# A change to a kernel

A Trainium2 kernel in raw Bass. Each change is traced through the code before it is run; then its result is given, and at the end why.

## The inputs

From the reference program:

~~~python
kernel_name = 'mk_conv_attn_hybrid_d2_conv_nchw128_r4_2dc75a'
~~~

The reference program's inputs, by name, type and shape:

~~~text
x: float32 [4, 32, 16, 16]
L0_conv_W_fc: float32 [32, 32]
L0_conv_b_fc: float32 [32]
L0_conv_gamma: float32 [32]
L0_conv_beta: float32 [32]
L1_ffn_sigma: float32 [16]
L1_ffn_phi: float32 [1024, 16]
L1_ffn_M_u: float32 [4, 3, 32, 32]
L1_ffn_M_phi_plus: float32 [4, 16, 32, 32]
L1_ffn_M_phi_minus: float32 [4, 16, 32, 32]
L1_ffn_log_weights: float32 [4]
L1_ffn_gumbel: float32 [4]
~~~

## The kernel

This version passes the check below. Parts that the changes do not touch are left out, as marked.

~~~python
from contextlib import ExitStack
import numpy as np
import concourse.bass as bass
from concourse import mybir
ALU = mybir.AluOpType
ACT = mybir.ActivationFunctionType
F32 = mybir.dt.float32
F16 = mybir.dt.float16
I32 = mybir.dt.int32
AX_X = mybir.AxisListType.X
B, C, T = 4, 32, 256
P = B * C
HT = T // 2
NX = 4
K = 16
NTAU = 3
PH = P // C
PA = P // C
NM = T // PH
NS = NM // PA
NG = 4
EG = C // NG
PAD = PH
BN_EPS = 1e-5
GN_EPS = 1e-5
LN_EPS = 1e-5
RADIUS2 = 16.0 ** 2
USCALE = 256.0
PTOP = 2.0 ** 15
TINY = 1e-15
IDENT, CENTER, SAME_C, REP_K = (n * P for n in range(4))
SIGN = 4 * P
COL32 = SIGN + 2
BMASK = COL32 + B
NCONST = BMASK + B * 6
P_BIAS, P_GAMMA, P_BETA, P_SIGMA, P_LOGW, P_GUMBEL = 0, 1, 2, 3, 4, 4 + NX
P_EXPERT = P_GUMBEL + NX
P_RANK = P_EXPERT + NX
P_LENS = P_RANK + NX
P_WT = P_LENS + NX
NSMALL = P_WT + P
WARM_START, WARM_SILU, WARM_STD, WARM_Z, WARM_XM, WARM_LAST = 10, 2, 2, 1, 1, 1
def stu_hybrid_kernel(nc, x, consts, small, mfilt, phi, mu, out):
    with ExitStack() as ctx:
        def sb(name, shape, dt=F32):
            return ctx.enter_context(nc.sbuf_tensor(name, shape, dt))
        sems = {}
        def sem(name):
            if name not in sems:
                sems[name] = ctx.enter_context(nc.semaphore("s_" + name))
            return sems[name]
        bank = [ctx.enter_context(nc.psum_tensor(f"bank{i}", [P, 512], F32)) for i in range(4)]
        quad = ctx.enter_context(nc.psum_tensor("quad", [P, 4, 512], F32))
        chainA, chainB, gbank = bank[0], bank[1], (bank[2][:, :], bank[3][:, :])
        x_sb = sb("x_sb", [P, T])
        cst = sb("cst", [P, NCONST])
        ident16 = sb("ident16", [P, P], F16)
        sml = sb("sml", [P, NSMALL])
        m_sb = sb("m_sb", [P, C * C])
        junk = sb("junk", [P, C * C])
        phi_sb = sb("phi_sb", [P, T])
# ... lines 62 to 69 left out
        busy = sb("busy", [P, 1], F16)
        spare = sb("spare", [P, 8])
        tpos = sb("tpos", [P, T])
        maskp = sb("maskp", [P, T])
        eps = sb("eps", [P, 4])
        lg = sb("lg", [P, 6 * NX])
        tiny = sb("tiny", [P, 32])
        wsum = sb("wsum", [P, 2, NX])
        rw = sb("rw", [P, P])
# ... lines 79 to 84 left out
        hsq = sb("hsq", [P, T])
        thr = sb("thr", [P, 2, B])
        hb = sb("hb", [P, T])
        hgraph = sb("hgraph", [P, B, 2, T])
        deg = sb("deg", [P, 2, B])
        rdeg = sb("rdeg", [P, 2, B])
        rdegc = sb("rdegc", [P, T])
        xe = sb("xe", [P, 2, P])
        edgec = sb("edgec", [P, T])
        edget = sb("edget", [P, 2, B, C])
        conv = sb("conv", [P, T])
        cm = sb("cm", [P, T])
        bnst = sb("bnst", [P, B, 6])
        y = sb("y", [P, T])
# ... lines 99 to 117 left out
        res = sb("res", [P, T])
        ident = cst[:, IDENT:IDENT + P]
        logits, expl, soft, ranked, wts, onehot = (lg[:, n * NX:(n + 1) * NX] for n in range(6))
        (lmax, lsum, smax, ws, sig, sc_m, isc, p2_m, phimax, lrec, bnd, fmax, rowm, mul1, q1, bp, wsc, scm,
         length) = (tiny[:, n:n + 1] for n in range(19))
        mean, var, gstd, grstd = (st[:, n:n + 1] for n in range(4))
        bnaff = sb("bnaff", [P, 7])
        bvar, brstd, ba2, gamma2, beta2 = (bnaff[:, n + 2:n + 3] for n in range(5))
        power = sb("power", [P, 1])
        rs6 = sb("rs6", [P, 6])
        cs6 = sb("cs6", [P, 6])
        block = ctx.enter_context(nc.Block())
        mixbank = (gbank[0], chainB[:, :])
        edgebank = chainB[:, 0:T].rearrange("p (h b c) -> p h b c", h=2, b=B)
        gacc = tuple(acc.rearrange("p (s e a) -> p s e a", e=EG, a=PA)
                     for acc in (gbank[0], gbank[1], chainB[:, :], gbank[0]))
        backbank = (chainB, chainA)
        @block.sync
        def _(sp):
            sp.dma_start(x_sb[:, :], x).then_inc(sem("x_in"), 16)
            sp.dma_start(phi_sb[:, :], phi).then_inc(sem("phi_in"), 16)
            sp.dma_start(m_sb[:, :], mfilt).then_inc(sem("m_in"), 16)
            sp.dma_start(cst[:, :], consts).then_inc(sem("const_in"), 16)
            sp.dma_start(mu_sb[:, :, :], mu.rearrange("p (i f) -> p i f", i=NX)).then_inc(sem("mu_in"), 16)
            for half in range(2):
                t = slice(HT * half, HT * half + HT)
                sp.wait_ge(sem("res"), half + 1)
                sp.dma_start(out[:, t], res[:, t]).then_inc(sem("out"), 16)
            sp.wait_ge(sem("out"), 32)
        @block.gpsimd
        def _(pool):
            step = [0]
            def link(ins):
                step[0] += 1
                ins.then_inc(sem("pool_step"), 1)
                pool.wait_ge(sem("pool_step"), step[0])
            pool.memset(neghalf[:, :], -0.5).then_inc(sem("half"), 1)
            link(pool.memset(maskhalf[:, :], 0.0))
            for b in range(B):
                pool.memset(maskhalf[32 * b:32 * b + 32, b:b + 1], -0.5).then_inc(sem("half"), 1)
            pool.wait_ge(sem("half"), 1 + B)
            pool.memset(u2[:, :, 0:PAD], 0.0).then_inc(sem("zero"), 1)
            pool.memset(ones32[:, :], 1.0).then_inc(sem("ones"), 1)
            pool.iota(tpos[:, :], [[1, T]], base=0, channel_multiplier=0,
                      allow_small_or_imprecise_dtypes=True).then_inc(sem("tpos"), 1)
            pool.memset(power[:, :], -0.5).then_inc(sem("power"), 1)
            pool.wait_ge(sem("small_in"), 16)
            pool.wait_ge(sem("h"), 1)
            pool.tensor_scalar(hb[:, :], h[:, :], sml[:, P_BIAS:P_BIAS + 1], 0.0, ALU.add, ALU.add)\
                .then_inc(sem("hb"), 1)
            pool.wait_ge(sem("phi_in"), 16)
            pool.wait_ge(sem("const_in"), 16)
            pool.tensor_tensor(phis[:, :].rearrange("p (m s) -> p m s", s=2),
                               phi_sb[:, :].rearrange("p (m s) -> p m s", s=2),
                               cst[:, SIGN:SIGN + 2].unsqueeze(1).broadcast_to([P, HT, 2]), ALU.mult)\
                .then_inc(sem("phis"), 1)
            pool.wait_ge(sem("mu_in"), 16)
            pool.wait_ge(sem("wts"), 1)
            link(pool.tensor_tensor(mumix[:, :, :], mu_sb[:, :, :], wts.unsqueeze(2).broadcast_to([P, NX, C]),
                                    ALU.mult))
# ... lines 178 to 181 left out
            pool.tensor_tensor(brstd, bvar, power[:, :], ALU.pow).then_inc(sem("bn_rstd"), 1)
            pool.wait_ge(sem("scale_m"), 2)
            link(pool.tensor_scalar(mtap[:, :], mtap[:, :], scm, 0.0, ALU.mult, ALU.add))
            pool.wait_ge(sem("tpos"), 1)
            pool.wait_ge(sem("length"), 1)
            pool.tensor_scalar(maskp[:, :], tpos[:, :], length, isc, ALU.is_lt, ALU.mult).then_inc(sem("mask"), 1)
            for q in range(NG):
                pool.wait_ge(sem(f"g_low{q}"), 1)
# ... lines 190 to 194 left out
        def _(act):
            act.dma_start(sml[:, 0:P_WT], small[:, 0:P_WT]).then_inc(sem("small_in"), 16)
            act.dma_start(sml[:, P_WT:NSMALL], small[:, P_WT:NSMALL]).then_inc(sem("weight_in"), 16)
            loads = []
            def tables(func):
                loads.append(func)
                act.activation(spare[:, len(loads) - 1:len(loads)], eps[:, 0:1], func)
            def g_high(q):
                act.wait_ge(sem(f"g_psum{q}"), PH)
                act.activation(gh[:, :, EG * q:EG * q + EG, :], gacc[q], ACT.Copy).then_inc(sem(f"g_high{q}"), 1)
            act.wait_ge(sem("eps"), 1)
            tables(ACT.Sqrt)
            act.wait_ge(sem("gn_mv"), 1)
            act.activation(gstd, var, ACT.Sqrt, bias=eps[:, 0:1]).then_inc(sem("gn_std"), 1)
            act.wait_ge(sem("h"), 1)
            act.activation(hq[:, 0, :], h[:, :], ACT.Square).then_inc(sem("hsq_high"), 1)
            act.activation(hsq[:, :], h[:, :], ACT.Square).then_inc(sem("hsq"), 1)
            act.wait_ge(sem("small_in"), 16)
            act.activation(sig, sml[:, P_SIGMA:P_SIGMA + 1], ACT.Sqrt).then_inc(sem("sig"), 1)
            act.wait_ge(sem("sig"), 1)
            act.activation(sig, sig, ACT.Sqrt).then_inc(sem("sig"), 1)
            act.wait_ge(sem("logits"), 1)
            act.activation(expl, ranked, ACT.Exp, accum_out=lsum).then_inc(sem("expl"), 1)
            act.wait_ge(sem("xe_psum"), 1)
            act.activation(xe[:, :, :], gbank[1][:, 0:2 * P].rearrange("p (h f) -> p h f", h=2), ACT.Copy)\
               .then_inc(sem("xe"), 1)
            act.wait_ge(sem("m_in"), 16)
            act.activation(junk[:, :], m_sb[:, :], ACT.Abs, accum_out=rowm).then_inc(sem("rowm"), 1)
            def edge_rows(b):
                r = slice(32 * b, 32 * b + 32)
                act.wait_ge(sem("edge_psum"), b + 1)
                act.activation(edgec[r, :], chainA[r, 0:T], ACT.Copy).then_inc(sem("edgec"), 1)
            edge_rows(0)
            act.wait_ge(sem("mu_in"), 16)
            act.wait_ge(sem("rowm"), 1)
            act.activation(junk[:, 0:NX * C], mu_sb[:, :, :].rearrange("p i f -> p (i f)"), ACT.Abs, accum_out=mul1)\
               .then_inc(sem("rowm"), 1)
            edge_rows(1)
            act.wait_ge(sem("const_in"), 16)
            act.activation(ident16[:, :], ident, ACT.Copy).then_inc(sem("ident16"), 1)
            edge_rows(2)
            edge_rows(3)
            act.wait_ge(sem("rdegc_psum"), B)
            act.activation(rdegc[:, :], gbank[1][:, 0:T], ACT.Copy).then_inc(sem("rdegc"), 1)
            for n in range(2):
                act.wait_ge(sem("mix_psum"), n + 1)
                act.activation(mst[:, 16 * n:16 * n + 16, :], mixbank[n].rearrange("p (e d) -> p e d", d=C),
                               ACT.Copy).then_inc(sem("mst"), 1)
            act.wait_ge(sem("halves"), 1)
            act.wait_ge(sem("cm"), 1)
            act.activation(th[:, :], cm[:, :], ACT.Tanh, scale=ba2, bias=beta2).then_inc(sem("th"), 1)
            tables(ACT.Sqrt)
            act.wait_ge(sem("xm_psum"), 1)
            act.activation(sq[:, :], quad[:, 0, 0:T], ACT.Square).then_inc(sem("sq"), 1)
            act.wait_ge(sem("var_psum"), 1)
            act.activation(std[:, :], chainA[:, T:T + 2 * B], ACT.Sqrt, bias=eps[:, 2:3]).then_inc(sem("std"), 1)
            tables(ACT.Exp)
            g_high(0)
# ... lines 253 to 276 left out
        def _(pe):
            def keep_busy(dst, count):
                for _ in range(count):
                    pe.matmul(dst, busy[:, 0:1].broadcast_to([P, P]), busy[:, 0:1].broadcast_to([P, 512]),
                              start=True, stop=True)
            def turn(dst, src, signal):
                for n in range(2):
                    mm = pe.transpose(dst[:, n * P:(n + 1) * P], src[:, n * P:(n + 1) * P], ident)
                mm.then_inc(sem(signal), 1)
            def turn_rows(dst, rows, signal, halves=(0, 1)):
                for n in halves:
                    for b in range(B):
                        mm = pe.matmul(dst[32 * b:32 * b + 32, n * P:(n + 1) * P],
                                       rows[:, n * B + b:n * B + b + 1].broadcast_to([P, C]), ident,
                                       start=True, stop=True)
                        if n == halves[-1]:
                            mm.then_inc(sem(signal), 1)
            def taps(pair):
                for e in range(EG):
                    for n in pair:
                        r = slice(32 * n, 32 * n + 32)
                        for q in range(PH):
                            mm = pe.matmul(gacc[n][32 * q:32 * q + 32, :, e, :],
                                           mst[r, EG * n + e, :], phis[r, q:T:PH], start=True, stop=True)
                            if e == EG - 1:
                                mm.then_inc(sem(f"g_psum{n}"), 1)
            def mix(n):
                pe.matmul(mixbank[n], rw[:, :], m_sb[:, 512 * n:512 * n + 512], start=True, stop=True)\
                  .then_inc(sem("mix_psum"), 1)
            pe.wait_ge(sem("busy"), 1)
# ... lines 307 to 313 left out
            pe.wait_ge(sem("half"), 1 + B)
            pe.wait_ge(sem("hsq_high"), 1)
            pe.wait_ge(sem("hsq_low"), 1)
            for n in range(2):
                for part in range(2):
                    mm = pe.matmul(gbank[0][:, n * B:(n + 1) * B], hq[:, part, n * HT:(n + 1) * HT],
                                   maskhalf[:, :], start=(part == 0), stop=(part == 1))
            mm.then_inc(sem("sqi_psum"), 1)
            for b in range(B):
                r = slice(32 * b, 32 * b + 32)
                for part in range(2):
                    mm = pe.matmul(quad[:, b, :], neghalf[r, :],
                                   hq[r, part, :].unsqueeze(1).broadcast_to([32, 2, T]),
                                   start=False, stop=(part == 1), skip_group_check=True)
                mm.then_inc(sem(f"gram{b}"), 1)
            pe.wait_ge(sem("weight_in"), 16)
            for n in range(2):
                mm = pe.matmul(gbank[1][:, n * P:(n + 1) * P], h[:, n * HT:(n + 1) * HT], sml[:, P_WT:P_WT + P],
                               start=True, stop=True)
            mm.then_inc(sem("xe_psum"), 1)
            def edge_sums(b, n):
                pe.wait_ge(sem("compare"), 2 * b + n + 1)
                mm = pe.matmul(chainA[32 * b:32 * b + 32, 0:T], xe[:, n, 32 * b:32 * b + 32], hgraph[:, b, n, :],
                               start=(n == 0), stop=(n == 1))
                if n == 1:
                    mm.then_inc(sem("edge_psum"), 1)
            def turn_edges(b, dst):
                r = slice(32 * b, 32 * b + 32)
                pe.wait_ge(sem("edgec"), b + 1)
                if b:
                    pe.wait_ge(sem("edget_psum"), b)
                for n in range(2):
                    mm = pe.matmul(dst[:, n, :], edgec[r, n * P:(n + 1) * P],
                                   cst[r, IDENT + 32 * b:IDENT + 32 * b + 32], start=True, stop=True)
                mm.then_inc(sem("edget_psum"), 1)
            pe.wait_ge(sem("xe"), 1)
            pe.wait_ge(sem("const_in"), 16)
            edge_sums(0, 0)
            edge_sums(0, 1)
            edge_sums(1, 0)
            for b in range(1, B):
                edge_sums(b, 1)
                turn_edges(b - 1, edgebank[:, :, b - 1, :])
                if b < B - 1:
                    edge_sums(b + 1, 0)
            pe.wait_ge(sem("rdeg"), 1)
            turn_rows(gbank[1], rdeg[:, :, :].rearrange("p h b -> p (h b)"), "rdegc_psum")
            turn_edges(B - 1, quad[:, 1, 0:2 * C].rearrange("p (h c) -> p h c", h=2))
            pe.wait_ge(sem("ones"), 1)
            pe.wait_ge(sem("bp"), 1)
            pe.matmul(gbank[0][:, 2 * B:2 * B + 1], ones32[:, :], bp, start=True, stop=True)\
              .then_inc(sem("bound_psum"), 1)
            pe.wait_ge(sem("edget"), 2)
            for n in range(2):
                for b in range(B):
                    mm = pe.matmul(quad[32 * b:32 * b + 32, 0, 0:T], edget[:, n, b, :], hgraph[:, b, n, :],
                                   start=(n == 0), stop=(n == 1))
                    if n == 1:
                        mm.then_inc(sem("vert_psum"), 1)
            pe.wait_ge(sem("m_in"), 16)
            pe.wait_ge(sem("rw"), 1)
            mix(0)
            mix(1)
            pe.wait_ge(sem("bnst"), 1)
            pe.matmul(chainA[:, 0:B * 6], cst[:, SAME_C:SAME_C + P], bnst[:, :, :].rearrange("p b s -> p (b s)"),
                      start=True, stop=True).then_inc(sem("bn_psum"), 1)
            pe.wait_ge(sem("phis"), 1)
            pe.wait_ge(sem("mst"), 1)
            pe.wait_ge(sem("rdegc"), 1)
            taps((0, 1))
            pe.wait_ge(sem("vert"), 1)
            pe.matmul(quad[:, 0, 0:T], cst[:, CENTER:CENTER + P], x_sb[:, :], start=True, stop=False)
            keep_busy(quad[:, 2, :], WARM_SILU)
            pe.wait_ge(sem("silu"), 1)
            pe.matmul(quad[:, 0, 0:T], cst[:, CENTER:CENTER + P], silu[:, :], start=False, stop=True)\
              .then_inc(sem("xm_psum"), 1)
            def variance(n_th):
                pe.wait_ge(sem("sq"), n_th)
                for n in range(2):
                    mm = pe.matmul(chainA[:, T + n * B:T + (n + 1) * B], sq[:, n * P:(n + 1) * P],
                                   cst[:, COL32:COL32 + B], start=True, stop=True)
                mm.then_inc(sem("var_psum"), 1)
            keep_busy(quad[:, 2, :], WARM_XM)
            variance(1)
# ... lines 398 to 437 left out
            def to_phases(part, b, dst):
                for q in range(PH):
                    pe.matmul(dst[32 * q:32 * q + 32, :], ident16[:, 32 * b:32 * b + 32],
                              u2[:, part, PAD - q:PAD - q + T], start=True, stop=True).then_inc(sem(f"v_psum{b}"), 1)
            def convolve(half, g, part, steps, first=False, last=False):
                acc = gbank[half].rearrange("p (b t) -> p b t", b=B)
                for s in steps:
                    begin = HT * half - PH * PA * s
                    lag = max(0, -begin)
                    mm = pe.matmul(acc[:, :, lag:HT], g[:, s, :, :].rearrange("p e a -> p (e a)"),
                                   v2[:, part, :, begin + lag:begin + HT],
                                   start=(first and s == steps[0]), stop=(last and s == steps[-1]),
                                   skip_group_check=True)
                if last:
                    mm.then_inc(sem("stu_psum"), 1)
            def steps(half, zero_last=False):
                order = list(range(NS // 2 * (half + 1)))
                return order[1:] + order[:1] if zero_last else order
            pe.wait_ge(sem("ident16"), 1)
# ... lines 457 to 493 left out
        def _(dve):
            step = [0]
            def mark(ins):
                step[0] += 1
                ins.then_inc(sem("dve_step"), 1)
            def settle():
                dve.wait_ge(sem("dve_step"), step[0])
            def link(ins):
                mark(ins)
                settle()
            def g_high(q):
                dve.wait_ge(sem(f"g_psum{q}"), PH)
                dve.tensor_copy(gh[:, :, EG * q:EG * q + EG, :], gacc[q])\
                   .then_inc(sem(f"g_high{q}"), 1)
            def g_low(q):
                part = slice(EG * q, EG * q + EG)
                dve.wait_ge(sem(f"g_high{q}"), 1)
                dve.tensor_tensor(gl[:, :, part, :], gacc[q], gh[:, :, part, :], ALU.subtract)\
                   .then_inc(sem(f"g_low{q}"), 1)
            dve.memset(busy[:, :], 1.0).then_inc(sem("busy"), 1)
            for n, v in enumerate((GN_EPS, BN_EPS, LN_EPS, LN_EPS * USCALE ** -2)):
                ins = dve.memset(eps[:, n:n + 1], v)
# ... lines 516 to 523 left out
            settle()
            dve.tensor_scalar(h[:, :], x_sb[:, :], mean, grstd, ALU.subtract, ALU.mult).then_inc(sem("h"), 1)
            mark(dve.reduce_max(lmax, logits, AX_X))
            dve.wait_ge(sem("h"), 1)
            settle()
            dve.tensor_scalar(ranked, logits, lmax, None, ALU.subtract).then_inc(sem("logits"), 1)
            dve.wait_ge(sem("hsq"), 1)
            dve.wait_ge(sem("hsq_high"), 1)
            dve.tensor_tensor(hq[:, 1, :], hsq[:, :], hq[:, 0, :], ALU.subtract).then_inc(sem("hsq_low"), 1)
            dve.wait_ge(sem("phi_in"), 16)
            mark(dve.tensor_reduce(phimax, phi_sb[:, :], AX_X, ALU.max, apply_absolute_value=True))
            dve.wait_ge(sem("sqi_psum"), 1)
            dve.tensor_scalar(thr[:, :, :].rearrange("p h b -> p (h b)"), gbank[0][:, 0:2 * B], -1.0, -RADIUS2 / 2,
                              ALU.mult, ALU.add).then_inc(sem("thr"), 1)
            def compare(b, n):
                dve.wait_ge(sem(f"gram{b}"), 1)
                dve.tensor_scalar(hgraph[:, b, n, :], quad[:, b, n * T:(n + 1) * T], thr[:, n, b:b + 1],
                                  0.0, ALU.is_gt, ALU.add, accum_out=deg[:, n, b:b + 1]).then_inc(sem("compare"), 1)
            def edges_scaled(first, last, turned):
                dve.tensor_tensor(edget[:, :, first:last, :], turned,
                                  rdeg[:, :, first:last].unsqueeze(3).broadcast_to([P, 2, last - first, C]), ALU.mult)\
                   .then_inc(sem("edget"), 1)
            dve.wait_ge(sem("thr"), 1)
            compare(0, 0)
            dve.wait_ge(sem("expl"), 1)
            mark(dve.reciprocal(lrec, lsum))
            compare(0, 1)
            settle()
            mark(dve.tensor_scalar(soft, expl, lrec, None, ALU.mult))
            compare(1, 0)
            settle()
            mark(dve.reduce_max(smax, soft, AX_X))
            compare(1, 1)
            settle()
            mark(dve.scalar_tensor_tensor(out=ranked, in0=soft, scalar=smax, in1=sml[:, P_RANK:P_RANK + NX],
                                          op0=ALU.is_equal, op1=ALU.mult))
            compare(2, 0)
            settle()
            mark(dve.reduce_max(fmax, ranked, AX_X))
            compare(2, 1)
            settle()
            mark(dve.scalar_tensor_tensor(out=wts, in0=ranked, scalar=fmax, in1=soft,
                                          op0=ALU.is_equal, op1=ALU.subtract))
            compare(3, 0)
            settle()
            dve.tensor_tensor(wts, wts, soft, ALU.add).then_inc(sem("wts"), 1)
            compare(3, 1)
            dve.wait_ge(sem("wts"), 1)
            dve.wait_ge(sem("sig"), 2)
            mark(dve.scalar_tensor_tensor(out=wsum[:, 0, :], in0=wts, scalar=sig, in1=sml[:, P_EXPERT:P_EXPERT + NX],
                                          op0=ALU.mult, op1=ALU.mult, accum_out=ws))
            dve.wait_ge(sem("compare"), 2 * B)
            dve.reciprocal(rdeg[:, :, :], deg[:, :, :]).then_inc(sem("rdeg"), 1)
            settle()
            mark(dve.tensor_tensor(q1, ws, phimax, ALU.mult))
            dve.wait_ge(sem("rdeg"), 1)
            dve.wait_ge(sem("edget_psum"), B - 1)
            edges_scaled(0, B - 1, edgebank[:, :, 0:B - 1, :])
            settle()
            dve.wait_ge(sem("rowm"), 2)
            dve.scalar_tensor_tensor(out=bp, in0=rowm, scalar=q1, in1=mul1, op0=ALU.mult, op1=ALU.add)\
               .then_inc(sem("bp"), 1)
            mark(dve.tensor_scalar(onehot, ranked, fmax, None, ALU.is_equal))
            mark(dve.tensor_scalar(gamma2, sml[:, P_GAMMA:P_GAMMA + 1], 0.5, None, ALU.mult))
            mark(dve.tensor_scalar(beta2, sml[:, P_BETA:P_BETA + 1], 0.5, None, ALU.mult))
            dve.wait_ge(sem("edget_psum"), B)
            edges_scaled(B - 1, B, quad[:, 1, 0:2 * C].rearrange("p (h b c) -> p h b c", h=2, b=1))
            dve.wait_ge(sem("bound_psum"), 1)
            link(dve.tensor_scalar(bnd, gbank[0][:, 2 * B:2 * B + 1], TINY, None, ALU.max))
            link(dve.tensor_scalar(p2_m.bitcast(I32), bnd.bitcast(I32), 0x7F800000, None, ALU.bitwise_and))
            link(dve.reciprocal(sc_m, p2_m))
            link(dve.scalar_tensor_tensor(out=wsc, in0=sc_m, scalar=PTOP / 2, in1=ws, op0=ALU.mult, op1=ALU.mult))
            dve.wait_ge(sem("const_in"), 16)
            dve.tensor_scalar(rw[:, :], cst[:, REP_K:REP_K + P], wsc, None, ALU.mult).then_inc(sem("rw"), 1)
            dve.wait_ge(sem("vert_psum"), B)
            dve.wait_ge(sem("rdegc"), 1)
            dve.tensor_tensor(conv[:, :], quad[:, 0, 0:T], rdegc[:, :], ALU.mult).then_inc(sem("vert"), 1)
            dve.wait_ge(sem("vert"), 1)
            dve.wait_ge(sem("hb"), 1)
            link(dve.tensor_tensor(conv[:, :], conv[:, :], hb[:, :], ALU.add))
            link(dve.bn_stats(cs6[:, :], conv[:, :]))
            dve.tensor_tensor(bnst[:, :, :], cst[:, BMASK:BMASK + B * 6].rearrange("p (b s) -> p b s", b=B),
                              cs6[:, :].unsqueeze(1).broadcast_to([P, B, 6]), ALU.mult).then_inc(sem("bnst"), 1)
            dve.scalar_tensor_tensor(out=wsum[:, 1, :], in0=onehot, scalar=1.0, in1=sml[:, P_LENS:P_LENS + NX],
                                     op0=ALU.mult, op1=ALU.mult, accum_out=length).then_inc(sem("length"), 1)
            dve.wait_ge(sem("bn_psum"), 1)
            dve.bn_aggr(bnaff[:, 0:2], chainA[:, 0:B * 6]).then_inc(sem("bn_mv"), 1)
            dve.wait_ge(sem("bn_mv"), 1)
            dve.tensor_scalar(bvar, bnaff[:, 1:2], BN_EPS, None, ALU.add).then_inc(sem("bn_var"), 1)
            dve.tensor_scalar(cm[:, :], conv[:, :], bnaff[:, 0:1], None, ALU.subtract).then_inc(sem("cm"), 1)
            dve.wait_ge(sem("bn_rstd"), 1)
            settle()
            dve.tensor_tensor(ba2, brstd, gamma2, ALU.mult).then_inc(sem("halves"), 1)
            dve.wait_ge(sem("halves"), 1)
            dve.wait_ge(sem("cm"), 1)
            dve.tensor_scalar(y[:, :], cm[:, :], ba2, beta2, ALU.mult, ALU.add).then_inc(sem("y"), 1)
            dve.tensor_scalar(isc, p2_m, 2.0 / PTOP / USCALE, None, ALU.mult).then_inc(sem("scale_m"), 1)
            dve.tensor_scalar(scm, sc_m, PTOP / 2, None, ALU.mult).then_inc(sem("scale_m"), 1)
            dve.wait_ge(sem("y"), 1)
            dve.wait_ge(sem("th"), 1)
            dve.scalar_tensor_tensor(out=silu[:, :], in0=th[:, :], scalar=1.0, in1=y[:, :],
                                     op0=ALU.add, op1=ALU.mult).then_inc(sem("silu"), 1)
            dve.wait_ge(sem("silu"), 1)
            dve.tensor_tensor(x1[:, :], silu[:, :], x_sb[:, :], ALU.add).then_inc(sem("x1"), 1)
            dve.wait_ge(sem("sq"), 1)
            dve.tensor_copy(xm[:, :], quad[:, 0, 0:T]).then_inc(sem("xm"), 1)
            dve.wait_ge(sem("std"), 1)
            dve.reciprocal(rstd[:, :], std[:, :]).then_inc(sem("rstd"), 1)
            dve.wait_ge(sem("xm"), 1)
            dve.wait_ge(sem("rstdc_psum"), B)
            dve.tensor_tensor(z[:, :], xm[:, :], chainA[:, 0:T], ALU.mult).then_inc(sem("z"), 1)
            g_low(0)
            dve.wait_ge(sem("zt_psum"), 1)
# ... lines 637 to 701 left out
def kernel(x, L0_conv_W_fc, L0_conv_b_fc, L0_conv_gamma, L0_conv_beta, L1_ffn_sigma, L1_ffn_phi, L1_ffn_M_u,
# ... lines 703 to 709 left out
    small[:, P_BIAS] = np.tile(as_np(L0_conv_b_fc), B)
    small[:, P_GAMMA] = np.tile(as_np(L0_conv_gamma), B)
    small[:, P_BETA] = np.tile(as_np(L0_conv_beta), B)
    small[:, P_SIGMA] = np.tile(as_np(L1_ffn_sigma), P // K)
# ... lines 714 to 719 left out
    phi4 = np.tile(as_np(L1_ffn_phi)[:T].T, (P // K, 1))
# ... lines 721 to 732 left out
    aps = [nc.dram_tensor(n, a.shape, mybir.dt.from_np(a.dtype), kind="ExternalInput").ap() for n, a in ins.items()]
    out = nc.dram_tensor("out", (P, T), F32, kind="ExternalOutput").ap()
# ... lines 735 to 738 left out
~~~

## The check

Each version is built for the chip and then run in the instruction-level simulator with its race detector on. The run must end, and the outputs must be finite and agree with the reference within bounds. A version can fail by a data race, a semaphore race, a deadlock, NaN or inf, wrong values, a read of memory that it has not written, or a refusal by the build. The simulator fills memory that was never written with NaN and refuses most reads of bytes that still belong to an earlier tile.

## Change 1, to the kernel above

~~~diff
--- before.py
+++ after.py
@@ -39,6 +39,7 @@
 P_LENS = P_RANK + NX
 P_WT = P_LENS + NX
 NSMALL = P_WT + P
+WARM_EDGES = 256
 WARM_START, WARM_SILU, WARM_STD, WARM_Z, WARM_XM, WARM_LAST = 10, 2, 2, 1, 1, 1
 def stu_hybrid_kernel(nc, x, consts, small, mfilt, phi, mu, out):
     with ExitStack() as ctx:
@@ -70,6 +71,7 @@
         busy = sb("busy", [P, 1], F16)
         spare = sb("spare", [P, 8])
         tpos = sb("tpos", [P, T])
+        diag = sb("diag", [P, P])
         maskp = sb("maskp", [P, T])
         eps = sb("eps", [P, 4])
         lg = sb("lg", [P, 6 * NX])
@@ -85,14 +87,14 @@
         hsq = sb("hsq", [P, T])
         thr = sb("thr", [P, 2, B])
         hb = sb("hb", [P, T])
-        hgraph = sb("hgraph", [P, B, 2, T])
-        deg = sb("deg", [P, 2, B])
+        hgraph = sb("hgraph", [P, B, 2, T], F16)
+        h2 = sb("h2", [P, 2, T], F16)
+        ht2 = sb("ht2", [P, 2, B, 1 + 2 * C], F16)
         rdeg = sb("rdeg", [P, 2, B])
         rdegc = sb("rdegc", [P, T])
-        xe = sb("xe", [P, 2, P])
-        edgec = sb("edgec", [P, T])
-        edget = sb("edget", [P, 2, B, C])
-        conv = sb("conv", [P, T])
+        edge = sb("edge", [P, 2, B, C])
+        edge2 = sb("edge2", [P, 2, 2, B, C], F16)
+        vert = sb("vert", [P, T])
         cm = sb("cm", [P, T])
         bnst = sb("bnst", [P, B, 6])
         y = sb("y", [P, T])
@@ -118,8 +120,8 @@
         res = sb("res", [P, T])
         ident = cst[:, IDENT:IDENT + P]
         logits, expl, soft, ranked, wts, onehot = (lg[:, n * NX:(n + 1) * NX] for n in range(6))
-        (lmax, lsum, smax, ws, sig, sc_m, isc, p2_m, phimax, lrec, bnd, fmax, rowm, mul1, q1, bp, wsc, scm,
-         length) = (tiny[:, n:n + 1] for n in range(19))
+        (lmax, lsum, ws, sig, sc_m, isc, p2_m, phimax, lrec, bnd, fmax, rowm, rowphi, mul1, bp, wsp, scm,
+         length) = (tiny[:, n:n + 1] for n in range(18))
         mean, var, gstd, grstd = (st[:, n:n + 1] for n in range(4))
         bnaff = sb("bnaff", [P, 7])
         bvar, brstd, ba2, gamma2, beta2 = (bnaff[:, n + 2:n + 3] for n in range(5))
@@ -128,7 +130,8 @@
         cs6 = sb("cs6", [P, 6])
         block = ctx.enter_context(nc.Block())
         mixbank = (gbank[0], chainB[:, :])
-        edgebank = chainB[:, 0:T].rearrange("p (h b c) -> p h b c", h=2, b=B)
+        edgebank = chainB[:, 0:2 * B * (1 + C)].rearrange("p (h b c) -> p h b c", h=2, b=B)
+        convps = quad[:, 1, 0:T]
         gacc = tuple(acc.rearrange("p (s e a) -> p s e a", e=EG, a=PA)
                      for acc in (gbank[0], gbank[1], chainB[:, :], gbank[0]))
         backbank = (chainB, chainA)
@@ -160,9 +163,15 @@
             pool.memset(ones32[:, :], 1.0).then_inc(sem("ones"), 1)
             pool.iota(tpos[:, :], [[1, T]], base=0, channel_multiplier=0,
                       allow_small_or_imprecise_dtypes=True).then_inc(sem("tpos"), 1)
+            link(pool.iota(diag[:, :], [[1, P]], base=0, channel_multiplier=-1,
+                           allow_small_or_imprecise_dtypes=True))
+            pool.tensor_scalar(ident16[:, :], diag[:, :], 0.0, 1.0, ALU.is_equal, ALU.mult).then_inc(sem("ident16"), 1)
+            pool.memset(ht2[:, :, :, 0:1], 1.0).then_inc(sem("ht_ones"), 1)
             pool.memset(power[:, :], -0.5).then_inc(sem("power"), 1)
+            pool.wait_ge(sem("h"), 1)
+            pool.wait_ge(sem("h_high"), 1)
+            pool.tensor_tensor(h2[:, 1, :], h[:, :], h2[:, 0, :], ALU.subtract).then_inc(sem("h_low"), 1)
             pool.wait_ge(sem("small_in"), 16)
-            pool.wait_ge(sem("h"), 1)
             pool.tensor_scalar(hb[:, :], h[:, :], sml[:, P_BIAS:P_BIAS + 1], 0.0, ALU.add, ALU.add)\
                 .then_inc(sem("hb"), 1)
             pool.wait_ge(sem("phi_in"), 16)
@@ -171,6 +180,9 @@
                                phi_sb[:, :].rearrange("p (m s) -> p m s", s=2),
                                cst[:, SIGN:SIGN + 2].unsqueeze(1).broadcast_to([P, HT, 2]), ALU.mult)\
                 .then_inc(sem("phis"), 1)
+            pool.wait_ge(sem("rowm"), 1)
+            pool.wait_ge(sem("phimax"), 1)
+            pool.tensor_tensor(rowphi, rowm, phimax, ALU.mult).then_inc(sem("rowphi"), 1)
             pool.wait_ge(sem("mu_in"), 16)
             pool.wait_ge(sem("wts"), 1)
             link(pool.tensor_tensor(mumix[:, :, :], mu_sb[:, :, :], wts.unsqueeze(2).broadcast_to([P, NX, C]),
@@ -209,31 +221,28 @@
             act.wait_ge(sem("h"), 1)
             act.activation(hq[:, 0, :], h[:, :], ACT.Square).then_inc(sem("hsq_high"), 1)
             act.activation(hsq[:, :], h[:, :], ACT.Square).then_inc(sem("hsq"), 1)
+            act.activation(h2[:, 0, :], h[:, :], ACT.Copy).then_inc(sem("h_high"), 1)
             act.wait_ge(sem("small_in"), 16)
             act.activation(sig, sml[:, P_SIGMA:P_SIGMA + 1], ACT.Sqrt).then_inc(sem("sig"), 1)
             act.wait_ge(sem("sig"), 1)
             act.activation(sig, sig, ACT.Sqrt).then_inc(sem("sig"), 1)
             act.wait_ge(sem("logits"), 1)
-            act.activation(expl, ranked, ACT.Exp, accum_out=lsum).then_inc(sem("expl"), 1)
-            act.wait_ge(sem("xe_psum"), 1)
-            act.activation(xe[:, :, :], gbank[1][:, 0:2 * P].rearrange("p (h f) -> p h f", h=2), ACT.Copy)\
-               .then_inc(sem("xe"), 1)
+            act.activation(expl, soft, ACT.Exp, accum_out=lsum).then_inc(sem("expl"), 1)
+            act.wait_ge(sem("ht_psum"), 1)
+            act.activation(ht2[:, :, :, 1:1 + 2 * C].rearrange("p h b c -> p (h b) c"),
+                           gbank[1].rearrange("p (g c) -> p g c", c=2 * C), ACT.Copy).then_inc(sem("ht"), 1)
             act.wait_ge(sem("m_in"), 16)
             act.activation(junk[:, :], m_sb[:, :], ACT.Abs, accum_out=rowm).then_inc(sem("rowm"), 1)
-            def edge_rows(b):
-                r = slice(32 * b, 32 * b + 32)
-                act.wait_ge(sem("edge_psum"), b + 1)
-                act.activation(edgec[r, :], chainA[r, 0:T], ACT.Copy).then_inc(sem("edgec"), 1)
-            edge_rows(0)
             act.wait_ge(sem("mu_in"), 16)
             act.wait_ge(sem("rowm"), 1)
             act.activation(junk[:, 0:NX * C], mu_sb[:, :, :].rearrange("p i f -> p (i f)"), ACT.Abs, accum_out=mul1)\
-               .then_inc(sem("rowm"), 1)
-            edge_rows(1)
-            act.wait_ge(sem("const_in"), 16)
-            act.activation(ident16[:, :], ident, ACT.Copy).then_inc(sem("ident16"), 1)
-            edge_rows(2)
-            edge_rows(3)
+               .then_inc(sem("mul1"), 1)
+            def edge_high(n, first, last):
+                act.wait_ge(sem("edge"), n)
+                act.activation(edge2[:, 0, :, first:last, :], edge[:, :, first:last, :], ACT.Copy)\
+                   .then_inc(sem("edge_high"), 1)
+            edge_high(1, 0, B - 1)
+            edge_high(2, B - 1, B)
             act.wait_ge(sem("rdegc_psum"), B)
             act.activation(rdegc[:, :], gbank[1][:, 0:T], ACT.Copy).then_inc(sem("rdegc"), 1)
             for n in range(2):
@@ -326,62 +335,64 @@
                                    hq[r, part, :].unsqueeze(1).broadcast_to([32, 2, T]),
                                    start=False, stop=(part == 1), skip_group_check=True)
                 mm.then_inc(sem(f"gram{b}"), 1)
-            pe.wait_ge(sem("weight_in"), 16)
-            for n in range(2):
-                mm = pe.matmul(gbank[1][:, n * P:(n + 1) * P], h[:, n * HT:(n + 1) * HT], sml[:, P_WT:P_WT + P],
-                               start=True, stop=True)
-            mm.then_inc(sem("xe_psum"), 1)
+            pe.wait_ge(sem("ident16"), 1)
+            pe.wait_ge(sem("h_high"), 1)
+            pe.wait_ge(sem("h_low"), 1)
+            turned = gbank[1].rearrange("p (h b k c) -> p h b k c", h=2, b=B, k=2)
+            for part in range(2):
+                for n in range(2):
+                    mm = pe.matmul(turned[:, n, :, part, :], h2[:, part, n * HT:(n + 1) * HT], ident16[:, :],
+                                   start=True, stop=True)
+            mm.then_inc(sem("ht_psum"), 1)
             def edge_sums(b, n):
                 pe.wait_ge(sem("compare"), 2 * b + n + 1)
-                mm = pe.matmul(chainA[32 * b:32 * b + 32, 0:T], xe[:, n, 32 * b:32 * b + 32], hgraph[:, b, n, :],
-                               start=(n == 0), stop=(n == 1))
+                for half in range(2):
+                    pairs = hgraph[:, b, n, half * P:(half + 1) * P]
+                    pe.matmul(edgebank[:, half, b, :], pairs, ht2[:, n, b, 0:1 + C],
+                              start=(n == 0), stop=False, skip_group_check=True)
+                    mm = pe.matmul(edgebank[:, half, b, 1:1 + C], pairs, ht2[:, n, b, 1 + C:1 + 2 * C],
+                                   start=False, stop=(n == 1), skip_group_check=True)
                 if n == 1:
                     mm.then_inc(sem("edge_psum"), 1)
-            def turn_edges(b, dst):
-                r = slice(32 * b, 32 * b + 32)
-                pe.wait_ge(sem("edgec"), b + 1)
-                if b:
-                    pe.wait_ge(sem("edget_psum"), b)
+            pe.wait_ge(sem("ht"), 1)
+            pe.wait_ge(sem("ht_ones"), 1)
+            for b in range(B):
                 for n in range(2):
-                    mm = pe.matmul(dst[:, n, :], edgec[r, n * P:(n + 1) * P],
-                                   cst[r, IDENT + 32 * b:IDENT + 32 * b + 32], start=True, stop=True)
-                mm.then_inc(sem("edget_psum"), 1)
-            pe.wait_ge(sem("xe"), 1)
-            pe.wait_ge(sem("const_in"), 16)
-            edge_sums(0, 0)
-            edge_sums(0, 1)
-            edge_sums(1, 0)
-            for b in range(1, B):
-                edge_sums(b, 1)
-                turn_edges(b - 1, edgebank[:, :, b - 1, :])
-                if b < B - 1:
-                    edge_sums(b + 1, 0)
-            pe.wait_ge(sem("rdeg"), 1)
-            turn_rows(gbank[1], rdeg[:, :, :].rearrange("p h b -> p (h b)"), "rdegc_psum")
-            turn_edges(B - 1, quad[:, 1, 0:2 * C].rearrange("p (h c) -> p h c", h=2))
+                    edge_sums(b, n)
+                    if b and (b < B - 1 or n == 0):
+                        pe.matmul(chainA[:, 0:WARM_EDGES], busy[:, 0:1].broadcast_to([P, P]),
+                                  busy[:, 0:1].broadcast_to([P, WARM_EDGES]), start=True, stop=True)
             pe.wait_ge(sem("ones"), 1)
             pe.wait_ge(sem("bp"), 1)
             pe.matmul(gbank[0][:, 2 * B:2 * B + 1], ones32[:, :], bp, start=True, stop=True)\
               .then_inc(sem("bound_psum"), 1)
-            pe.wait_ge(sem("edget"), 2)
-            for n in range(2):
-                for b in range(B):
-                    mm = pe.matmul(quad[32 * b:32 * b + 32, 0, 0:T], edget[:, n, b, :], hgraph[:, b, n, :],
-                                   start=(n == 0), stop=(n == 1))
-                    if n == 1:
-                        mm.then_inc(sem("vert_psum"), 1)
+            pe.wait_ge(sem("const_in"), 16)
+            pe.wait_ge(sem("hb"), 1)
+            pe.matmul(convps, ident, hb[:, :], start=True, stop=False)
+            pe.wait_ge(sem("rdeg"), 2)
+            turn_rows(gbank[1], rdeg[:, :, :].rearrange("p h b -> p (h b)"), "rdegc_psum")
+            for part in range(2):
+                pe.wait_ge(sem("edge_low") if part else sem("edge_high"), 2)
+                for n in range(2):
+                    for b in range(B):
+                        mm = pe.matmul(quad[32 * b:32 * b + 32, 0, 0:T], edge2[:, part, n, b, :], hgraph[:, b, n, :],
+                                       start=(part == 0 and n == 0), stop=(part == 1 and n == 1))
+                        if part == 1 and n == 1:
+                            mm.then_inc(sem("vert_psum"), 1)
+            pe.wait_ge(sem("weight_in"), 16)
+            pe.wait_ge(sem("vert"), 1)
+            pe.matmul(convps, sml[:, P_WT:P_WT + P], vert[:, :], start=False, stop=True).then_inc(sem("conv_psum"), 1)
             pe.wait_ge(sem("m_in"), 16)
             pe.wait_ge(sem("rw"), 1)
             mix(0)
-            mix(1)
             pe.wait_ge(sem("bnst"), 1)
             pe.matmul(chainA[:, 0:B * 6], cst[:, SAME_C:SAME_C + P], bnst[:, :, :].rearrange("p b s -> p (b s)"),
                       start=True, stop=True).then_inc(sem("bn_psum"), 1)
+            mix(1)
             pe.wait_ge(sem("phis"), 1)
             pe.wait_ge(sem("mst"), 1)
             pe.wait_ge(sem("rdegc"), 1)
             taps((0, 1))
-            pe.wait_ge(sem("vert"), 1)
             pe.matmul(quad[:, 0, 0:T], cst[:, CENTER:CENTER + P], x_sb[:, :], start=True, stop=False)
             keep_busy(quad[:, 2, :], WARM_SILU)
             pe.wait_ge(sem("silu"), 1)
@@ -524,25 +535,37 @@
             settle()
             dve.tensor_scalar(h[:, :], x_sb[:, :], mean, grstd, ALU.subtract, ALU.mult).then_inc(sem("h"), 1)
             mark(dve.reduce_max(lmax, logits, AX_X))
-            dve.wait_ge(sem("h"), 1)
-            settle()
-            dve.tensor_scalar(ranked, logits, lmax, None, ALU.subtract).then_inc(sem("logits"), 1)
+            settle()
+            dve.tensor_scalar(soft, logits, lmax, None, ALU.subtract).then_inc(sem("logits"), 1)
+            mark(dve.scalar_tensor_tensor(out=ranked, in0=logits, scalar=lmax, in1=sml[:, P_RANK:P_RANK + NX],
+                                          op0=ALU.is_equal, op1=ALU.mult))
             dve.wait_ge(sem("hsq"), 1)
             dve.wait_ge(sem("hsq_high"), 1)
             dve.tensor_tensor(hq[:, 1, :], hsq[:, :], hq[:, 0, :], ALU.subtract).then_inc(sem("hsq_low"), 1)
+            settle()
+            mark(dve.reduce_max(fmax, ranked, AX_X))
             dve.wait_ge(sem("phi_in"), 16)
-            mark(dve.tensor_reduce(phimax, phi_sb[:, :], AX_X, ALU.max, apply_absolute_value=True))
+            dve.tensor_reduce(phimax, phi_sb[:, :], AX_X, ALU.max, apply_absolute_value=True)\
+               .then_inc(sem("phimax"), 1)
             dve.wait_ge(sem("sqi_psum"), 1)
             dve.tensor_scalar(thr[:, :, :].rearrange("p h b -> p (h b)"), gbank[0][:, 0:2 * B], -1.0, -RADIUS2 / 2,
                               ALU.mult, ALU.add).then_inc(sem("thr"), 1)
             def compare(b, n):
                 dve.wait_ge(sem(f"gram{b}"), 1)
                 dve.tensor_scalar(hgraph[:, b, n, :], quad[:, b, n * T:(n + 1) * T], thr[:, n, b:b + 1],
-                                  0.0, ALU.is_gt, ALU.add, accum_out=deg[:, n, b:b + 1]).then_inc(sem("compare"), 1)
-            def edges_scaled(first, last, turned):
-                dve.tensor_tensor(edget[:, :, first:last, :], turned,
+                                  None, ALU.is_gt).then_inc(sem("compare"), 1)
+            def degrees(first, last):
+                dve.wait_ge(sem("edge_psum"), last)
+                dve.reciprocal(rdeg[:, :, first:last], edgebank[:, :, first:last, 0]).then_inc(sem("rdeg"), 1)
+            def edges_scaled(first, last):
+                dve.tensor_tensor(edge[:, :, first:last, :], edgebank[:, :, first:last, 1:1 + C],
                                   rdeg[:, :, first:last].unsqueeze(3).broadcast_to([P, 2, last - first, C]), ALU.mult)\
-                   .then_inc(sem("edget"), 1)
+                   .then_inc(sem("edge"), 1)
+            def edges_low(n, first, last):
+                dve.wait_ge(sem("edge_high"), n)
+                dve.wait_ge(sem("edge"), n)
+                dve.tensor_tensor(edge2[:, 1, :, first:last, :], edge[:, :, first:last, :],
+                                  edge2[:, 0, :, first:last, :], ALU.subtract).then_inc(sem("edge_low"), 1)
             dve.wait_ge(sem("thr"), 1)
             compare(0, 0)
             dve.wait_ge(sem("expl"), 1)
@@ -552,65 +575,59 @@
             mark(dve.tensor_scalar(soft, expl, lrec, None, ALU.mult))
             compare(1, 0)
             settle()
-            mark(dve.reduce_max(smax, soft, AX_X))
-            compare(1, 1)
-            settle()
-            mark(dve.scalar_tensor_tensor(out=ranked, in0=soft, scalar=smax, in1=sml[:, P_RANK:P_RANK + NX],
-                                          op0=ALU.is_equal, op1=ALU.mult))
-            compare(2, 0)
-            settle()
-            mark(dve.reduce_max(fmax, ranked, AX_X))
-            compare(2, 1)
-            settle()
             mark(dve.scalar_tensor_tensor(out=wts, in0=ranked, scalar=fmax, in1=soft,
                                           op0=ALU.is_equal, op1=ALU.subtract))
-            compare(3, 0)
+            compare(1, 1)
             settle()
             dve.tensor_tensor(wts, wts, soft, ALU.add).then_inc(sem("wts"), 1)
-            compare(3, 1)
+            compare(2, 0)
             dve.wait_ge(sem("wts"), 1)
             dve.wait_ge(sem("sig"), 2)
             mark(dve.scalar_tensor_tensor(out=wsum[:, 0, :], in0=wts, scalar=sig, in1=sml[:, P_EXPERT:P_EXPERT + NX],
                                           op0=ALU.mult, op1=ALU.mult, accum_out=ws))
-            dve.wait_ge(sem("compare"), 2 * B)
-            dve.reciprocal(rdeg[:, :, :], deg[:, :, :]).then_inc(sem("rdeg"), 1)
-            settle()
-            mark(dve.tensor_tensor(q1, ws, phimax, ALU.mult))
+            compare(2, 1)
+            settle()
+            dve.wait_ge(sem("rowphi"), 1)
+            dve.wait_ge(sem("mul1"), 1)
+            dve.scalar_tensor_tensor(out=bp, in0=rowphi, scalar=ws, in1=mul1, op0=ALU.mult, op1=ALU.add)\
+               .then_inc(sem("bp"), 1)
+            mark(dve.tensor_scalar(wsp, ws, PTOP / 4, None, ALU.mult))
+            compare(3, 0)
+            degrees(0, B - 1)
+            compare(3, 1)
             dve.wait_ge(sem("rdeg"), 1)
-            dve.wait_ge(sem("edget_psum"), B - 1)
-            edges_scaled(0, B - 1, edgebank[:, :, 0:B - 1, :])
-            settle()
-            dve.wait_ge(sem("rowm"), 2)
-            dve.scalar_tensor_tensor(out=bp, in0=rowm, scalar=q1, in1=mul1, op0=ALU.mult, op1=ALU.add)\
-               .then_inc(sem("bp"), 1)
+            edges_scaled(0, B - 1)
+            degrees(B - 1, B)
+            dve.wait_ge(sem("rdeg"), 2)
+            edges_scaled(B - 1, B)
+            edges_low(1, 0, B - 1)
+            edges_low(2, B - 1, B)
+            dve.wait_ge(sem("bound_psum"), 1)
+            link(dve.tensor_scalar(bnd, gbank[0][:, 2 * B:2 * B + 1], TINY, None, ALU.max))
+            mark(dve.tensor_scalar(sc_m.bitcast(I32), bnd.bitcast(I32), 0x7F800000, 0x7F800000,
+                                   ALU.bitwise_and, ALU.bitwise_xor))
+            mark(dve.tensor_scalar(p2_m.bitcast(I32), bnd.bitcast(I32), 0x7F800000, None, ALU.bitwise_and))
+            settle()
+            dve.wait_ge(sem("const_in"), 16)
+            dve.tensor_scalar(rw[:, :], cst[:, REP_K:REP_K + P], sc_m, wsp, ALU.mult, ALU.mult).then_inc(sem("rw"), 1)
+            dve.wait_ge(sem("vert_psum"), B)
+            dve.wait_ge(sem("rdegc"), 1)
+            dve.tensor_tensor(vert[:, :], quad[:, 0, 0:T], rdegc[:, :], ALU.mult).then_inc(sem("vert"), 1)
             mark(dve.tensor_scalar(onehot, ranked, fmax, None, ALU.is_equal))
             mark(dve.tensor_scalar(gamma2, sml[:, P_GAMMA:P_GAMMA + 1], 0.5, None, ALU.mult))
             mark(dve.tensor_scalar(beta2, sml[:, P_BETA:P_BETA + 1], 0.5, None, ALU.mult))
-            dve.wait_ge(sem("edget_psum"), B)
-            edges_scaled(B - 1, B, quad[:, 1, 0:2 * C].rearrange("p (h b c) -> p h b c", h=2, b=1))
-            dve.wait_ge(sem("bound_psum"), 1)
-            link(dve.tensor_scalar(bnd, gbank[0][:, 2 * B:2 * B + 1], TINY, None, ALU.max))
-            link(dve.tensor_scalar(p2_m.bitcast(I32), bnd.bitcast(I32), 0x7F800000, None, ALU.bitwise_and))
-            link(dve.reciprocal(sc_m, p2_m))
-            link(dve.scalar_tensor_tensor(out=wsc, in0=sc_m, scalar=PTOP / 2, in1=ws, op0=ALU.mult, op1=ALU.mult))
-            dve.wait_ge(sem("const_in"), 16)
-            dve.tensor_scalar(rw[:, :], cst[:, REP_K:REP_K + P], wsc, None, ALU.mult).then_inc(sem("rw"), 1)
-            dve.wait_ge(sem("vert_psum"), B)
-            dve.wait_ge(sem("rdegc"), 1)
-            dve.tensor_tensor(conv[:, :], quad[:, 0, 0:T], rdegc[:, :], ALU.mult).then_inc(sem("vert"), 1)
-            dve.wait_ge(sem("vert"), 1)
-            dve.wait_ge(sem("hb"), 1)
-            link(dve.tensor_tensor(conv[:, :], conv[:, :], hb[:, :], ALU.add))
-            link(dve.bn_stats(cs6[:, :], conv[:, :]))
+            dve.wait_ge(sem("conv_psum"), 1)
+            link(dve.bn_stats(cs6[:, :], convps))
             dve.tensor_tensor(bnst[:, :, :], cst[:, BMASK:BMASK + B * 6].rearrange("p (b s) -> p b s", b=B),
                               cs6[:, :].unsqueeze(1).broadcast_to([P, B, 6]), ALU.mult).then_inc(sem("bnst"), 1)
+            settle()
             dve.scalar_tensor_tensor(out=wsum[:, 1, :], in0=onehot, scalar=1.0, in1=sml[:, P_LENS:P_LENS + NX],
                                      op0=ALU.mult, op1=ALU.mult, accum_out=length).then_inc(sem("length"), 1)
             dve.wait_ge(sem("bn_psum"), 1)
             dve.bn_aggr(bnaff[:, 0:2], chainA[:, 0:B * 6]).then_inc(sem("bn_mv"), 1)
             dve.wait_ge(sem("bn_mv"), 1)
             dve.tensor_scalar(bvar, bnaff[:, 1:2], BN_EPS, None, ALU.add).then_inc(sem("bn_var"), 1)
-            dve.tensor_scalar(cm[:, :], conv[:, :], bnaff[:, 0:1], None, ALU.subtract).then_inc(sem("cm"), 1)
+            dve.tensor_scalar(cm[:, :], convps, bnaff[:, 0:1], None, ALU.subtract).then_inc(sem("cm"), 1)
             dve.wait_ge(sem("bn_rstd"), 1)
             settle()
             dve.tensor_tensor(ba2, brstd, gamma2, ALU.mult).then_inc(sem("halves"), 1)
@@ -618,7 +635,7 @@
             dve.wait_ge(sem("cm"), 1)
             dve.tensor_scalar(y[:, :], cm[:, :], ba2, beta2, ALU.mult, ALU.add).then_inc(sem("y"), 1)
             dve.tensor_scalar(isc, p2_m, 2.0 / PTOP / USCALE, None, ALU.mult).then_inc(sem("scale_m"), 1)
-            dve.tensor_scalar(scm, sc_m, PTOP / 2, None, ALU.mult).then_inc(sem("scale_m"), 1)
+            dve.tensor_scalar(scm, sc_m, PTOP / 4, None, ALU.mult).then_inc(sem("scale_m"), 1)
             dve.wait_ge(sem("y"), 1)
             dve.wait_ge(sem("th"), 1)
             dve.scalar_tensor_tensor(out=silu[:, :], in0=th[:, :], scalar=1.0, in1=y[:, :],
~~~

### Trace

1. The diff, in order.
- Constants and buffers: `WARM_EDGES`, `diag`, `hgraph` as F16, `h2`, `ht2` [P,2,4,65], `edge`, `edge2`, `vert`. `deg`, `xe`, `edgec`, `edget`, `conv`, `smax`, `q1`, `wsc` go.
- `edgebank` widens to 2·4·33 = 264 columns of `chainB`; `convps` is `quad[:, 1, 0:T]`.
- Pool: builds `ident16`, the ones of `ht2`, `h2` low, `rowphi`.
- ACT: `h2` high, `ht2` copy out of `gbank[1]`, `edge_high`; `mul1` gets its own semaphore.
- PE: turns `h2` into `gbank[1]`; edge sums go to `chainB`; warm matmuls to `chainA`; vertex sums in two parts; conv in `convps`; `mix(1)` moves later.
- DVE: expert choice from the logits, `degrees`, split `edges_scaled`, `edges_low`, a bit-xor reciprocal, BN read from `convps`.

2. `ident16` and `ht2`. Does anyone read them unwritten? Pool links the iota before the compare that writes `ident16`; PE waits `ident16`, `h_high` and `h_low`. `turned` covers 2·4·2·32 = 512 columns, all written by four matmuls of 128 columns each. ACT waits `ht_psum` and copies 8 groups of 64 into columns 1..64; Pool writes column 0. PE waits both `ht` and `ht_ones`. Closed.

3. `h2` low. It reads `h` and `h2[:, 0, :]` behind `wait_ge(sem("h"), 1)` and `wait_ge(sem("h_high"), 1)`. Operands are SBUF, legal for Pool. `rowphi` waits `rowm` and `phimax`, one increment each now that `mul1` has its own name. Closed.

4. Is there a cycle of waits? ACT reaches `rowm` after `ht_psum`, which needs `h_low`; Pool issues that before its `rowm` wait. DVE waits `rowphi` and `mul1` before `compare(3, 0)`. Neither depends on that compare. PE waits `bp` after all the edge sums, and `bp` is issued before `compare(3, 0)`. `edge_high` n needs `edge` n, `edges_low` needs `edge_high` n, and PE needs `edge_low` 2. No cycle.

5. Expert choice. `soft` holds the shifted logits, ACT reads it for Exp, and DVE overwrites it only after `wait_ge(sem("expl"), 1)`. `ranked` is marked and settled before `fmax`, and `fmax` is settled before its use in `wts`. Closed.

6. The scale. Flipping the exponent field e gives 255−e, so `sc_m` is 2^(128−e) = 2/`p2_m`. `wsp` uses PTOP/4 and `scm` uses PTOP/4, so both products equal the old PTOP/2 over `p2_m`. Closed.

7. `edge_sums`, b = 0, by hand. All outputs are in one bank, `chainB`, over 128 partitions.
- n=0, half 0: `start=(n == 0)` clears the bank's bits, writes columns 0..32, then adds the low part to 32 of them.
- n=0, half 1: start is true again, and writes the columns of half 1.
- n=1, half 0: start False.

Does the second start disturb half 0? The Trainium skill (PSUM) states that a first matmul clears the bits of the whole 2 KiB bank on the quadrants written, and that the other open group's next matmul then overwrites its partial sum. So n=1 would replace, not add to, the n=0 sums of half 0, for every b. Degrees and edge means of half 0 would count only vertices 128..255. `skip_group_check=True` turns the group check off for these matmuls. This is a value fault; its effect at the output depends on the data and on bounds that are not printed.

8. Who touches `chainB` while PE is writing it? DVE order near the end of the compares:
`compare(3, 0)`, `degrees(0, B - 1)`, `compare(3, 1)`, `edges_scaled(0, B - 1)`, `degrees(B - 1, B)`.
`degrees(0, 3)` waits `edge_psum` ≥ 3, satisfied when `edge_sums(2, 1)` ends. It reads `edgebank[:, :, 0:3, 0]` from `chainB`.

9. PE on the other side. After b=2 comes a warm matmul in `chainA`, then `edge_sums(3, 0)` waits `compare` ≥ 2·3+0+1 = 7. That value is reached by `compare(3, 0)`, which precedes `degrees(0, 3)` on DVE. So PE is released to write columns for b=3 of `chainB` by an instruction in front of the DVE read; no wait makes PE follow `degrees`. In reverse, DVE waits only for `edge_psum` 3, not for the b=3 work. The two are unordered on the same bank and the same four quadrants.

10. Is it harmless because the columns differ? Columns for b=3 and b=0..2 are disjoint, so no byte is shared. The Trainium skill (PSUM) says two engines on one bank and quadrant at once collide even at disjoint columns, a TensorE write against a VectorE read included. The hazard therefore stands. Both are released by about the same event, the end of `compare(3, 0)`, so overlap is likely as well as permitted.

11. The second occurrence: `edge_sums(3, 1)` waits `compare` ≥ 8, from `compare(3, 1)`. The next DVE read is `edges_scaled(0, 3)`, which waits only `rdeg` ≥ 1, set by `degrees(0, 3)`. It reads 2·3·32 = 192 columns per partition of `chainB` while PE writes the same bank with four matmuls. Again nothing orders them. `degrees(3, 4)` waits `edge_psum` 4 and is sound.

12. How did the removed code stand here? It read `edgebank` after `edget_psum` 3 while the last turn went to `quad[:, 1, 0:2 * C]`, another bank. That separation is gone: b=3 now lands in `chainB` with the rest.

13. Remaining places. The warm matmul's `chainA` is next written by the BN matmul on the same engine, which `bn_aggr` awaits. `turn_rows` on `gbank[1]` follows PE's `ht` wait, so ACT's read is over. `convps` is written after PE has seen `compare` 8, past the compares of bank 1; `bn_stats` waits `conv_psum`. Its group opens with `start=True` on `hb` and nothing else starts in that bank before the close. `mix(1)` on `chainB` follows `edge_low`, hence all edge reads. Lines left out around the earlier gram matmuls do not bear on this.

14. Weighing. Two faults appear: the unordered PE write and DVE read of one bank (steps 8 to 11), and the second `start` that drops half 0's first sums (step 7). The bank conflict is met during the run, before outputs are compared, and follows from the waits whatever the data; the lost sums would show only in the final comparison. The forecast is a race report on `chainB`, with wrong values as the fallback.

Verdict before the run: it fails with a data race (chance of passing: 15 in 100).

### Result

The version failed with a data race.

~~~text
PsumBankConflict: PSUM bank conflict (core 0): PE WRITE(bank1) and the earlier DVE READ(bank1) both use PSUM bank 1, partitions 0-31, and nothing orders them: the earlier instruction is DVE instruction #32 and engine PE is only synchronized with DVE instructions through #31.
Prior Instruction I-760 : DVE Reciprocal wait:S[s_edge_psum]>=3 out=[dt.float32@rdeg_set:[[8, 128], [4, 2], [1, 3]]] in=[dt.float32@bank1_set:[[512, 128], [132, 2], [33, 3]]]  update:S[s_rdeg]++1
Current Instruction I-278 :  PE Matmult wait:S[s_compare]>=7 out=[dt.float32@bank1_set+99:[[512, 128], [1, 33]]] in=[dt.float16@ht2_set+195:[[520, 128], [1, 33]], dt.float16@hgraph_set+1536:[[2048, 128], [1, 128]]] start_tensor_calc=True stop_tensor_calc=False tile_size=(128, 128) tile_position=(0, 0) 
~~~

## Trying a fix

Step 9 found this fault: I-760 is `degrees(0, B - 1)`, and I-278, at offset 99 = 3·33, opens batch 3's sums after `compare` 7. Step 11's `edges_scaled` conflict needs the same cure, a separate bank; step 7's lost sums need each half's group closed first.

~~~diff
--- before.py
+++ after.py
@@ -132,4 +132,7 @@
         mixbank = (gbank[0], chainB[:, :])
         edgebank = chainB[:, 0:2 * B * (1 + C)].rearrange("p (h b c) -> p h b c", h=2, b=B)
+        edgelast = quad[:, 2, 0:2 * (1 + C)].rearrange("p (h b c) -> p h b c", h=2, b=1)
+        def edge_psums(first, last):
+            return edgelast if first == B - 1 else edgebank[:, :, first:last, :]
         convps = quad[:, 1, 0:T]
         gacc = tuple(acc.rearrange("p (s e a) -> p s e a", e=EG, a=PA)
@@ -345,13 +348,14 @@
                                    start=True, stop=True)
             mm.then_inc(sem("ht_psum"), 1)
-            def edge_sums(b, n):
-                pe.wait_ge(sem("compare"), 2 * b + n + 1)
-                for half in range(2):
+            def edge_sums(b, half):
+                dst = edge_psums(b, b + 1)
+                for n in range(2):
+                    pe.wait_ge(sem("compare"), 2 * b + n + 1)
                     pairs = hgraph[:, b, n, half * P:(half + 1) * P]
-                    pe.matmul(edgebank[:, half, b, :], pairs, ht2[:, n, b, 0:1 + C],
+                    pe.matmul(dst[:, half, 0, :], pairs, ht2[:, n, b, 0:1 + C],
                               start=(n == 0), stop=False, skip_group_check=True)
-                    mm = pe.matmul(edgebank[:, half, b, 1:1 + C], pairs, ht2[:, n, b, 1 + C:1 + 2 * C],
+                    mm = pe.matmul(dst[:, half, 0, 1:1 + C], pairs, ht2[:, n, b, 1 + C:1 + 2 * C],
                                    start=False, stop=(n == 1), skip_group_check=True)
-                if n == 1:
+                if half == 1:
                     mm.then_inc(sem("edge_psum"), 1)
             pe.wait_ge(sem("ht"), 1)
@@ -359,5 +363,5 @@
             for b in range(B):
                 for n in range(2):
-                    edge_sums(b, n)
+                    edge_sums(b, half=n)
                     if b and (b < B - 1 or n == 0):
                         pe.matmul(chainA[:, 0:WARM_EDGES], busy[:, 0:1].broadcast_to([P, P]),
@@ -557,7 +561,7 @@
             def degrees(first, last):
                 dve.wait_ge(sem("edge_psum"), last)
-                dve.reciprocal(rdeg[:, :, first:last], edgebank[:, :, first:last, 0]).then_inc(sem("rdeg"), 1)
+                dve.reciprocal(rdeg[:, :, first:last], edge_psums(first, last)[:, :, :, 0]).then_inc(sem("rdeg"), 1)
             def edges_scaled(first, last):
-                dve.tensor_tensor(edge[:, :, first:last, :], edgebank[:, :, first:last, 1:1 + C],
+                dve.tensor_tensor(edge[:, :, first:last, :], edge_psums(first, last)[:, :, :, 1:1 + C],
                                   rdeg[:, :, first:last].unsqueeze(3).broadcast_to([P, 2, last - first, C]), ALU.mult)\
                    .then_inc(sem("edge"), 1)
~~~

Batch 3 now goes to bank 2 of `quad`, whose compares end at `compare` 6, before the wait for 7; its reads end before `edge_low` 2, which precedes the next printed write there. Each half finishes its group before the next start clears the bits. The waits gain no cycle. Left-out uses of bank 2 and the float tolerances remain the risk; passing is the likelier outcome. Chance of passing: 82 in 100.

The patched version passed the check.

The run shows no bank conflict and outputs within the bounds in the simulator; the patched version was not run on a chip. The patch cures the race by moving batch 3. Its reordered groups, not tested alone, give up half 1's `n=0` sums ahead of the second compare. "needs the same cure" and "need each half's group closed first" are too strong: by the printed code and the PSUM page, a wait of PE on `edge` 1 before batch 3's first sum, and one `start` per bank, would also do.

## Why change 1 failed

The deciding rule is the message's: two engines on one PSUM bank and the same partitions need an order, which agrees with the Trainium skill's PSUM page, disjoint columns included. Before the change, the degrees were read from SBUF, and the last turn's own bank kept PE's writes apart from the read of `edges_scaled`. By that page a second `start` in an open bank also drops the other half's earlier sums. A run on a chip could be harmed: such overlap raises `PSUM_COLLISION` and corrupts reads. Whether these two overlap in time there is not run.

The trace in hindsight. The forecast was right. Steps 8 to 10 decided it. Step 10's "overlap is likely" was a guess about timing; the message shows only missing order. Step 11's pair is not in the message and was not run alone. Step 7's second fault follows from the PSUM page but was not reached by this result; the patched version does not have it, since each half's group is complete before the next `start` in its bank.

To carry over. When two engines use the same 32-partition quadrants of one PSUM bank, check that each access of one is ordered before or after each access of the other, even where the columns differ, and that no `start` falls there while another group is still open.
